# A change to a kernel

A Trainium2 kernel in raw Bass. Each change is traced through the code before it is run; then its result is given, and at the end why.

## The inputs

From the reference program:

~~~python
kernel_name = 'mk_prb_d4_jaxref_r8_2caa55'
~~~

The reference program's inputs, by name, type and shape:

~~~text
L0_attn_x: float32 [1, 2048, 128]
L0_attn_ln_g: float32 [128]
L0_attn_ln_b: float32 [128]
L0_attn_W_in: float32 [128, 512]
L0_attn_conv_w: float32 [256, 4]
L0_attn_conv_b: float32 [256]
L0_attn_W_x: float32 [256, 40]
L0_attn_W_dt: float32 [8, 256]
L0_attn_b_dt: float32 [256]
L0_attn_A_log: float32 [256, 16]
L0_attn_Dskip: float32 [256]
L0_attn_W_out: float32 [256, 128]
L0_ffn_w_gate: float32 [352, 128]
L0_ffn_w_up: float32 [352, 128]
L0_ffn_w_down: float32 [128, 352]
L1_attn_Wq: float32 [128, 128]
L1_attn_bq: float32 [128]
L1_attn_Wk: float32 [128, 128]
L1_attn_bk: float32 [128]
L1_attn_Wv: float32 [128, 128]
L1_attn_bv: float32 [128]
L1_attn_Wa: float32 [128, 1]
L1_attn_ba: float32 [1]
L1_attn_Wb: float32 [128, 1]
L1_attn_bb: float32 [1]
L1_attn_Wg: float32 [128, 128]
L1_attn_bg: float32 [128]
L1_attn_Wo: float32 [128, 128]
L1_attn_bo: float32 [128]
L1_ffn_router_w: float32 [8, 128]
L1_ffn_W1: float32 [8, 128, 512]
L1_ffn_b1: float32 [8, 512]
L1_ffn_W2: float32 [8, 512, 128]
L1_ffn_b2: float32 [8, 128]
L2_attn_Wq: float32 [128, 128]
L2_attn_bq: float32 [128]
L2_attn_Wk: float32 [128, 128]
L2_attn_bk: float32 [128]
L2_attn_Wv: float32 [128, 128]
L2_attn_bv: float32 [128]
L2_ffn_w_gate: int32 [384, 128]
L2_ffn_w_up: int32 [384, 128]
L2_ffn_w_down: int32 [128, 384]
L3_attn_Wq: float32 [128, 128]
L3_attn_bq: float32 [128]
L3_attn_Wk: float32 [128, 128]
L3_attn_bk: float32 [128]
L3_attn_Wv: float32 [128, 128]
L3_attn_bv: float32 [128]
L3_attn_Wo: float32 [128, 128]
L3_attn_bo: float32 [128]
L3_attn_m: float32 [16]
L3_ffn_w_gate: int32 [384, 128]
L3_ffn_w_up: int32 [384, 128]
L3_ffn_w_down: int32 [128, 384]
~~~

## The kernel

This version passes the check below. Parts that the changes do not touch are left out, as marked.

~~~python
import numpy as np
import concourse.bass as bass
from concourse import mybir
from contextlib import ExitStack
F32 = mybir.dt.float32
BF16 = mybir.dt.bfloat16
I32 = mybir.dt.int32
U32 = mybir.dt.uint32
ALU = mybir.AluOpType
ACT = mybir.ActivationFunctionType
AX = mybir.AxisListType
P = 128
T = 2048
TILES = T // P
BLK = 512
NBLK = T // BLK
TPB = BLK // P
LN_EPS = 1e-5
class Phase:
# ... lines 20 to 27 left out
    def sb(self, name, shape, dt=F32):
        return self.stack.enter_context(self.nc.sbuf_tensor(f"{self.name}_{name}", shape, dt))
    def sem(self, name):
        handle = self.nc.alloc_semaphore(f"{self.name}_{name}")
        Phase.semaphores.append(handle)
        return handle
# ... lines 34 to 39 left out
def blk(b):
    return bass.ts(b, BLK)
def layer_norm_phase(nc, S, name, add, out_f, pad, src=None, dst_t=None, gain=None, plus=False, arrived=None, also=None):
# ... lines 43 to 54 left out
                def _(pool):
                    also.gpsimd(pool)
                @block.sync
                def _(sp):
                    also.sync(sp)
# ... lines 60 to 123 left out
    def __init__(self, nc, S, ph, bank_turn, fetch=None):
        self.nc, self.S, self.bank_turn, self.fetch, self.add = nc, S, bank_turn, fetch, S.chained
# ... lines 126 to 200 left out
        self.nc, self.S, self.W, self.layers, self.banks = nc, S, W, layers, banks
        self.raw = ph.sb("raw", [P, len(layers), 3, HT, P], I32)
        self.wf = ph.sb("wf", [P, len(layers), 3, HT, P])
        self.loaded, self.cast, self.turned, self.copied = (ph.sem(n) for n in ("w_loaded", "w_cast", "w_turned", "w_copied"))
# ... lines 205 to 231 left out
            def _(sp):
                weights.sync(sp)
            @block.vector
            def _(dve):
                weights.vector(dve)
            @block.tensor
            def _(pe):
                weights.tensor(pe)
            @block.scalar
            def _(act):
                weights.scalar(act)
class IntFfn:
    def __init__(self, nc, S, layer, ph, banks, dst):
        self.nc, self.S, self.dst = nc, S, dst
        self.gate, self.up, self.out = banks
# ... lines 247 to 249 left out
        self.gate_done, self.up_done, self.silu_done, self.hid_done, self.down_done, self.stored = (
            ph.sem(n) for n in ("gate_done", "up_done", "silu_done", "hid_done", "down_done", "ffn_stored"))
    def tensor(self, pe, n):
# ... lines 253 to 256 left out
        self.nc.tensor.matmul(self.gate[:, :], self.wguT[:, 0, bass.ts(f, P)], x, start=True, stop=True).then_inc(self.gate_done, 1)
# ... lines 258 to 267 left out
    def scalar(self, act, n):
# ... lines 269 to 271 left out
        self.nc.scalar.activation(self.sg[n % 2][:, :], self.gate[:, :], ACT.Silu).then_inc(self.silu_done, 1)
# ... lines 273 to 279 left out
    def vector_out(self, dve, b):
        dve.wait_ge(self.down_done, b + 1)
        self.nc.vector.tensor_copy(self.dst[:, blk(b)], self.out[:, :]).then_inc(self.stored, 1)
DI, DS, DC, DR = 256, 16, 4, 8
JT = DI // P
# ... lines 285 to 290 left out
def fp4_quantize(nc, dve, src, dst, tmp, done, n0):
    amax, scale, inv, a, c = tmp
    n = n0
    def step(ins):
        nonlocal n
        n = n + 1
        ins.then_inc(done, 1)
        dve.wait_ge(done, n)
    wide = lambda s: s.unsqueeze(2).broadcast_to(list(src.shape))
    step(nc.vector.tensor_reduce(amax, src, AX.X, ALU.max, apply_absolute_value=True))
# ... lines 301 to 307 left out
    nc.vector.tensor_tensor(dst, a, wide(scale), ALU.mult).then_inc(done, 1)
    return n + 1
def fp4_scale(nc, dve, src, tmp, steps, ready, n):
    amax, scale, inv, a, c = tmp
    wide = lambda v: v.unsqueeze(2).broadcast_to(list(src.shape))
# ... lines 313 to 321 left out
def fp4_round(nc, pool, tmp, steps, ready, n):
    amax, scale, inv, a, c = tmp
    nc.gpsimd.tensor_tensor(a, a, c, ALU.add).then_inc(steps, 1)
    pool.wait_ge(steps, 2 * n + 1)
    nc.gpsimd.tensor_tensor(a, a, c, ALU.subtract).then_inc(steps, 1)
    pool.wait_ge(steps, 2 * n + 2)
    nc.gpsimd.tensor_tensor(a, a, scale.unsqueeze(2).broadcast_to(list(a.shape)), ALU.mult).then_inc(ready, 1)
def layer0_phases(nc, S, W):
    with Phase(nc, "l0") as big:
        XM = big.sb("XM", [P, DC - 1 + T])
        UC = big.sb("UC", [P, JT, T])
# ... lines 333 to 351 stand in the diff
        g_col, b_col = cols[:, 0:1], cols[:, 1:2]
        conv_b = [cols[:, 2 + j:3 + j] for j in range(JT)]
# ... lines 354 to 366 stand in the diff
                def load(dst, src):
                    sp.dma_start(dst, src).then_inc(loaded, 16)
                for i, w in enumerate(("ln_g", "ln_b")):
                    sp.dma_start(cols[:, i:i + 1], W["L0_attn_" + w].rearrange("(p a) -> p a", a=1)).then_inc(ln_loaded, 16)
                sp.wait_ge(zeroed, 2)
                for i, w in enumerate(("w_gate", "w_up")):
                    src = W["L0_ffn_" + w]
                    load(wraw[:, 3 * i * P:(3 * i + 2) * P].rearrange("p (f d) -> p f d", f=2),
                         src[0:2 * P, :].rearrange("(f p) d -> p f d", p=P))
                    load(wraw[0:FF0 - 2 * P, (3 * i + 2) * P:(3 * i + 3) * P], src[2 * P:FF0, :])
# ... lines 377 to 379 left out
                load(wx[:, :, :], W["L0_attn_W_x"].rearrange("(j p) c -> p j c", p=P))
                load(wdt[:, :], W["L0_attn_W_dt"])
                load(wout[:, :, :], W["L0_attn_W_out"].rearrange("(j p) c -> p j c", p=P))
                load(alog[:, :, :], W["L0_attn_A_log"].rearrange("(j p) s -> p j s", p=P))
                for i, w in enumerate(("conv_b", "b_dt", "Dskip")):
# ... lines 385 to 387 left out
                sp.wait_ge(ln_loaded, 32)
            @staticmethod
            def gpsimd(pool):
                nc.gpsimd.memset(wraw[96:P, 2 * P:3 * P], 0.0).then_inc(zeroed, 1)
# ... lines 392 to 408 stand in the diff
            cw_wide, expd, prepared = (ph.sem(n) for n in ("cw_wide", "expd", "prepared"))
            with ph.block() as block:
                @block.scalar
                def _(act):
                    nc.scalar.activation(alog[:, :, :], alog[:, :, :], ACT.Exp).then_inc(expd, 1)
                @block.tensor
                def _(pe):
                    for h in range(2):
                        last = nc.tensor.matmul(S.bank[h][:, :], S.ones[0:1, :], cw[0:1, h * BLK:(h + 1) * BLK],
                                                start=True, stop=True)
                    last.then_inc(cw_wide, 1)
                @block.vector
                def _(dve):
                    dve.wait_ge(cw_wide, 1)
                    for k in range(DC):
# ... lines 424 to 443 stand in the diff
            quant, turned = ph.sem("quant"), ph.sem("turned")
            nq = TPB * P // Q16
            xq = lambda b: S.TMPT[:, bass.ts(b, TPB), :].rearrange("p k (n q) -> p (k n) q", q=Q16)
            small = [[ph.sb(f"x{n}{i}", [P, nq]) for n in ("am", "sc", "in")] for i in range(2)]
# ... lines 448 to 457 stand in the diff
                        pool.wait_ge(x_scaled, b + 1)
                        fp4_round(nc, pool, tx(b), x_round, xq_ready, b)
                        if b:
                            pool.wait_ge(dt_ready, b)
                            nc.gpsimd.tensor_tensor(DTU[:, :, blk(b - 1)], DT[:, :, blk(b - 1)], UC[:, :, blk(b - 1)], ALU.mult)
                @block.tensor
                def _(pe):
                    def conv(b, j):
                        if b:
                            pe.wait_ge(uz_free, 4 * b)
                        for k in range(DC):
                            last = nc.tensor.matmul(S.bank[j][:, :], wins[:, k, j * P:(j + 1) * P],
                                                    XM[:, b * BLK + k:b * BLK + k + BLK], start=(k == 0), stop=(k == DC - 1))
                        last.then_inc(uz_done, 1)
                    for j in range(JT):
                        conv(0, j)
                    for b in range(NBLK):
                        for j in range(JT):
                            nc.tensor.matmul(S.bank[2 + j][:, :], win[:, DI + j * P:DI + (j + 1) * P],
# ... lines 477 to 502 stand in the diff
                            n = min(P, FF0 - f * P)
                            last = nc.tensor.transpose(S.bank[2 + i][:, f * P:f * P + P],
                                                       wraw[:, (3 * i + f) * P:(3 * i + f + 1) * P], S.ident[:, :])
                        last.then_inc(turned, 1)
                    for f in range(FT0):
                        n = min(P, FF0 - f * P)
                        last = nc.tensor.transpose(S.bank[4][0:n, f * P:(f + 1) * P], down[:, f * P:f * P + n], S.ident[:, :])
                    last.then_inc(turned, 1)
                @block.scalar
                def _(act):
                    def silu_u(b, j):
                        act.wait_ge(uz_done, 4 * b + j + 1)
                        nc.scalar.activation(UC[:, j, blk(b)], S.bank[j][:, :], ACT.Silu, bias=conv_b[j]).then_inc(uz_free, 1)
                    silu_u(0, 0)
                    silu_u(0, 1)
                    for b in range(NBLK):
                        for j in range(JT):
# ... lines 520 to 526 stand in the diff
                        if b:
                            act.wait_ge(dt_ready, b)
                        nc.scalar.activation(ey[:, :, :], xd[:, :, :], ACT.Exp).then_inc(ex_done, 1)
                        if b + 1 < NBLK:
                            silu_u(b + 1, 1)
                        act.wait_ge(ex_done, b + 1)
                        nc.scalar.activation(lny[:, :, :], ey[:, :, :], ACT.Ln, bias=S.one_col[:, 0:1]).then_inc(ln_done, 1)
                    for i in range(2):
                        act.wait_ge(turned, i + 1)
                        nc.scalar.activation(wgT[:, i, :], S.bank[2 + i][:, 0:FF0], ACT.Copy)
                    act.wait_ge(turned, 3)
                    nc.scalar.activation(wdT[:, 0:2, :], S.bank[4][:, 0:2 * P].rearrange("p (f d) -> p f d", f=2), ACT.Copy)
                    nc.scalar.activation(wdT[0:96, 2, :], S.bank[4][0:96, 2 * P:3 * P], ACT.Copy)
                @block.vector
                def _(dve):
                    def x_part(b):
                        if b >= 2:
                            dve.wait_ge(xq_ready, b - 1)
                        fp4_scale(nc, dve, S.XNT[:, bass.ts(b, TPB), :].rearrange("p k (n q) -> p (k n) q", q=Q16), tx(b), x_steps, x_scaled, b)
                    x_part(0)
# ... lines 547 to 565 stand in the diff
                        last.then_inc(clipped, 1)
                        if b + 1 < NBLK:
                            x_part(b + 1)
                        dve.wait_ge(ex_done, b + 1)
                        nc.vector.tensor_scalar(ser[:, :, :], ey[:, :, :], 1.0 / 3.0, -0.5, ALU.mult, ALU.add).then_inc(series, 1)
                        dve.wait_ge(series, 4 * b + 1)
                        nc.vector.tensor_tensor(ser[:, :, :], ser[:, :, :], ey[:, :, :], ALU.mult).then_inc(series, 1)
                        dve.wait_ge(series, 4 * b + 2)
                        nc.vector.scalar_tensor_tensor(ser[:, :, :], ser[:, :, :], 1.0, ey[:, :, :], ALU.add, ALU.mult).then_inc(series, 1)
                        dve.wait_ge(series, 4 * b + 3)
                        dve.wait_ge(ln_done, b + 1)
                        nc.vector.scalar_tensor_tensor(ser[:, :, :], lny[:, :, :], DT_SMALL, ser[:, :, :], ALU.add, ALU.min).then_inc(series, 1)
                        dve.wait_ge(series, 4 * b + 4)
                        for j in range(JT):
                            last = nc.vector.scalar_tensor_tensor(DT[:, j, blk(b)], S.bank[6 + j][:, :], b_dt[j], ser[:, j, :], ALU.add, ALU.max)
                        last.then_inc(dt_ready, 1)
# ... lines 582 to 711 stand in the diff
            nh = UT * FF0 // Q16
            small = [[ph.sb(f"h{n}{i}", [P, nh]) for n in ("am", "sc", "in")] for i in range(SETS)]
            wide_ = [[ph.sb(f"h{n}{i}", [P, nh, Q16]) for n in ("a", "c")] for i in range(SETS)]
            th = lambda u: [v[:, :] for v in small[u % SETS]] + [v[:, :, :] for v in wide_[u % SETS]]
            xqT = DT[:, 0, :]
# ... lines 717 to 719 left out
            (x_turned, xqT_ready, gu_done, silu_done, hid_done, h_steps, h_scaled, h_round, hq_ready, h_turned, hqT_ready, out_done,
             out_ready) = (
                ph.sem(n) for n in ("x_turned", "xqT_ready", "gu_done", "silu_done", "hid_done", "h_steps", "h_scaled", "h_round", "hq_ready",
                                    "h_turned", "hqT_ready", "out_done", "out_ready"))
            BG, BT, BX, BO = S.bank[0:4], S.bank[4:6], S.bank[6], S.bank[7]
            unit = lambda u: slice(u * UW, (u + 1) * UW)
            bt = lambda f: BT[f // 2][:, (f % 2) * UW:(f % 2 + 1) * UW]
            with ph.block() as block:
# ... lines 728 to 746 left out
                def _(pool):
                    for u in range(NU):
                        pool.wait_ge(h_scaled, u + 1)
                        fp4_round(nc, pool, th(u), h_round, hq_ready, u)
                @block.tensor
                def _(pe):
# ... lines 753 to 767 left out
                    def turn(u):
# ... lines 769 to 797 left out
                def _(act):
                    def silus(u):
                        b = u * UT // TPB
                        if u * UT % TPB == 0:
                            act.wait_ge(x_turned, b + 1)
                            nc.scalar.activation(xqT[:, blk(b)], BX[:, :], ACT.Copy).then_inc(xqT_ready, 1)
# ... lines 804 to 832 left out
CAP = -(-T * 5 // (NE * 4))
NORM_EPS = 1e-12
SLOTS = (NE - 1) * CAP
# ... lines 836 to 838 left out
def layer1_phases(nc, S, W):
    with Phase(nc, "l1") as big:
# ... lines 841 to 843 left out
        row = lambda w: w.rearrange("(a p) -> a p", a=1)
        with Phase(nc, "l1at") as att:
# ... lines 846 to 850 left out
            with Phase(nc, "l1p") as ph:
# ... lines 852 to 858 left out
                    ph.sem(n) for n in ("loaded", "zeroed", "rw_turned", "w_ready", "wide", "bwide_ready", "kv_done", "biased",
                                        "qg_done", "qg_ready"))
                LOADS = 13
                class Meanwhile:
# ... lines 863 to 878 left out
                    def gpsimd(pool):
# ... lines 880 to 883 left out
                        nc.gpsimd.affine_select(out=upto[:, :], in_=upto[:, :], compare_op=ALU.is_ge, fill=0.0, base=0,
                                                pattern=[[1, P]], channel_multiplier=-1).then_inc(made, 1)
# ... lines 886 to 888 left out
                        for l in range(LEVELS):
# ... lines 890 to 893 left out
                            for base, cm, st in ((0, 1, -2 * s), (s - 1, -1, 2 * s)):
                                n += 1
                                pool.wait_ge(made, n)
                                nc.gpsimd.affine_select(out=both, in_=both, compare_op=ALU.is_ge, fill=0.0, base=base,
                                                        pattern=[[st, P // (2 * s)], [0, 2 * s]], channel_multiplier=cm).then_inc(made, 1)
# ... lines 899 to 919 left out
                    def _(act):
                        for n in range(2 * NBLK):
                            i, b = divmod(n, NBLK)
                            act.wait_ge(qg_done, n + 1)
                            nc.scalar.activation((QT, GT)[i][:, blk(b)], S.bank[n % 2][:, :], (ACT.Identity, ACT.Sigmoid)[i],
                                                 bias=bqg[:, i:i + 1]).then_inc(qg_ready, 1)
                    @block.vector
                    def _(dve):
                        dve.wait_ge(rw_turned, 1)
                        nc.vector.tensor_copy(wt[:, KVC - NE:KVC], S.bank[7][:, 0:NE]).then_inc(w_ready, 1)
                        dve.wait_ge(wide, 1)
                        nc.vector.tensor_copy(bwide[:, :], S.bank[6][:, 0:KVC]).then_inc(bwide_ready, 1)
                        dve.wait_ge(bwide_ready, 1)
                        for t in range(CH):
                            dve.wait_ge(kv_done, t + 1)
                            nc.vector.tensor_tensor(KVA[:, t, :], S.bank[2 + t % 4][:, 0:KVC], bwide[:, :], ALU.add).then_inc(biased, 1)
# ... lines 936 to 957 left out
                    def _(sp):
                        ffn_weights.sync(sp)
                    @block.gpsimd
                    def _(pool):
                        for t in range(CH):
                            nc.gpsimd.indirect_dma_start(out=E.gx, out_offset=bass.IndirectOffsetOnAxis(ap=E.slot[:, t:t + 1], axis=0),
                                                         in_=S.XNT[:, t, :], in_offset=None).then_inc(E.scattered, 16)
# ... lines 965 to 1223 left out
                    ph.sem(n) for n in ("loaded", "zeroed", "u_done", "ut_done", "u_ready", "ut_ready", "s_done", "st_new", "ss_new", "p_done",
                                        "p_ready", "o_done", "og_ready", "y_done"))
                with ph.block() as block:
                    @block.sync
                    def _(sp):
                        sp.dma_start(wo[:, :], W["L1_attn_Wo"]).then_inc(loaded, 16)
                        sp.dma_start(bo[:, :], col(W["L1_attn_bo"])).then_inc(loaded, 16)
                        fetch_rows(sp, S, E)
                    @block.gpsimd
                    def _(pool):
                        nc.gpsimd.memset(ST[0][:, :], 0.0)
                        nc.gpsimd.memset(SS[0][:, :], 0.0).then_inc(zeroed, 1)
                        add_expert_zero(nc, pool, S, E)
# ... lines 1237 to 1323 left out
def fetch_rows(sp, S, E):
    full, rest = divmod(SLOTS, P)
# ... lines 1326 to 1336 left out
class ExpertZero:
    def __init__(self, nc, S, E, ph, first, count, banks):
        self.nc, self.S, self.E, self.first, self.count = nc, S, E, first, count
        self.up_bank, self.out_bank = banks[0:2], banks[2:4]
        self.hid = [ph.sb(f"hid{i}", [P, FE, BLK]) for i in range(2)]
        self.h_done, self.h_ready, self.y_done, self.y_ready = (ph.sem(n) for n in ("h_done", "h_ready", "y_done", "y_ready"))
    def tensor_up(self, pe, j):
        b, f = divmod(j, FE)
        at = self.S.XPAD + (self.first + b) * BLK
# ... lines 1346 to 1365 left out
def route_phase(nc, S, W, KVA, E):
        with Phase(nc, "l1r") as ph:
# ... lines 1368 to 1376 left out
            before = ph.sb("before", [P, P])
# ... lines 1378 to 1397 left out
            with ph.block() as block:
# ... lines 1399 to 1417 left out
                def _(pool):
# ... lines 1419 to 1427 left out
                    nc.gpsimd.affine_select(out=before[:, :], in_=before[:, :], compare_op=ALU.is_gt, fill=0.0, base=0,
                                            pattern=[[1, P]], channel_multiplier=-1).then_inc(made, 1)
# ... lines 1430 to 1468 left out
                def _(dve):
                    n = 0
                    def step(ins):
                        nonlocal n
                        n += 1
                        ins.then_inc(steps, 1)
                        dve.wait_ge(steps, n)
# ... lines 1476 to 1502 left out
                    for j in range(CH):
                        if j >= 2:
                            dve.wait_ge(ranked, j - 1)
                        a, lo, hi, p = ahead[j % 2], j * P, (j + 1) * P, prob[:, j:j + 1]
# ... lines 1507 to 1527 left out
def experts_phase(nc, S, W, E):
        with Phase(nc, "l1x") as ph:
# ... lines 1530 to 1535 left out
            wide = lambda q: min(BLK, SLOTS - q * BLK)
            tiles = [(k * P, min(P, CAP - k * P)) for k in range(CT)]
            with ph.block() as block:
                @block.sync
                def _(sp):
                    for e in range(1, NE):
                        sp.wait_ge(ys_ready, 2 * e)
                        at = (e - 1) * CAP
                        sp.dma_start(E.gy[at:at + (CT - 1) * P, :].rearrange("(n p) d -> p n d", p=P), ys[:, e - 1, 0:CT - 1, :]).then_inc(E.stored, 16)
                        sp.dma_start(E.gy[at + (CT - 1) * P:at + CAP, :], ys[0:tiles[-1][1], e - 1, CT - 1, :]).then_inc(E.stored, 16)
                @block.gpsimd
                def _(pool):
                    pool.wait_ge(E.stored, E.stores)
# ... lines 1549 to 1582 left out
                def _(act):
                    for q in range(0, GROUPS, 2):
                        act.wait_ge(x_turned, q + 1)
                        nc.scalar.activation(XG[:, q * BLK:q * BLK + wide(q)], S.bank[q][:, 0:wide(q)], ACT.Copy).then_inc(xg_act, 1)
                    for e in range(1, NE):
                        if e >= 3:
                            act.wait_ge(y_done, e - 2)
                        for f in (0, 2):
                            act.wait_ge(h_done, (e - 1) * FE + f + 1)
                            nc.scalar.activation(hid[e % 2][:, f, :], S.bank[f][:, 0:CAP], ACT.Relu, bias=E.b1[:, e * FE + f:e * FE + f + 1]).then_inc(h_act, 1)
# ... lines 1593 to 1617 left out
def layer2_phases(nc, S, W):
    if not S.chained:
        int_ffn_weights(nc, S, W, 2)
    with Phase(nc, "l2a") as ph:
# ... lines 1622 to 1636 left out
            ph.sem(n) for n in ("loaded", "mask_made", "qkv_done", "qkv_ready", "scored", "masked", "mx_ready", "shifted",
                                "ex_ready", "tot_ready", "rtot_ready", "pr_ready", "pr_turned", "pT_ready", "o_done", "o_ready"))
# ... lines 1639 to 1646 left out
        with ph.block() as block:
            @block.sync
            def _(sp):
                for i, n in enumerate("qkv"):
                    sp.dma_start(wqkv[:, i, :], W["L2_attn_W" + n]).then_inc(loaded, 16)
                    sp.dma_start(bias[:, i:i + 1], col(W["L2_attn_b" + n])).then_inc(loaded, 16)
            @block.gpsimd
            def _(pool):
# ... lines 1655 to 1657 left out
                for n, (m, base, cm, st) in enumerate(steps):
                    pool.wait_ge(mask_made, n + 1)
                    nc.gpsimd.affine_select(out=mask[:, m, :], in_=mask[:, m, :], compare_op=ALU.is_ge, fill=NEG, base=base,
                                            pattern=[[0, 3], [st, P]], channel_multiplier=cm).then_inc(mask_made, 1)
                for n, (m, base, st) in enumerate(((0, -REACH, 1), (2, P - 1 - REACH, -1))):
                    pool.wait_ge(mask_made, n + 3)
                    nc.gpsimd.affine_select(out=mask[:, m, :], in_=mask[:, m, :], compare_op=ALU.is_ge, fill=NEG, base=base,
                                            pattern=[[st, P]], channel_multiplier=0).then_inc(mask_made, 1)
# ... lines 1666 to 1813 left out
HEADS, HD = 16, 8
L2_EPS = 1e-12
def layer3_phases(nc, S, W):
    if not S.chained:
        int_ffn_weights(nc, S, W, 3)
    with Phase(nc, "l3a") as ph:
# ... lines 1820 to 1840 left out
            ph.sem(n) for n in ("loaded", "mrep_done", "wide", "small", "heads_made", "bwide_done", "qkv_done", "biased", "squared", "summed", "rooted",
                                "clipped", "rn_ready", "normed", "q_turned", "qhT_ready", "kv_done", "kvT_ready", "m2_done", "m2_ready", "o_done"))
        row = lambda w: w.rearrange("(a p) -> a p", a=1)
# ... lines 1844 to 1848 left out
        with ph.block() as block:
            @block.sync
            def _(sp):
                for i, n in enumerate("qkv"):
                    sp.dma_start(wqkv[:, i, :], W["L3_attn_W" + n]).then_inc(loaded, 16)
                    sp.dma_start(brow[0:1, bass.ts(i, P)], row(W["L3_attn_b" + n])).then_inc(loaded, 16)
                sp.dma_start(wo[:, :], W["L3_attn_Wo"]).then_inc(loaded, 16)
                sp.dma_start(bo[:, :], W["L3_attn_bo"].rearrange("(p a) -> p a", a=1)).then_inc(loaded, 16)
                sp.dma_start(mrow[0:1, :], row(W["L3_attn_m"])).then_inc(loaded, 16)
            @block.gpsimd
            def _(pool):
                nc.gpsimd.memset(heads[:, :, :], 1.0).then_inc(heads_made, 1)
                for n, (base, cm, st) in enumerate(((0, 1, -HD), (HD - 1, -1, HD))):
                    pool.wait_ge(heads_made, n + 1)
                    nc.gpsimd.affine_select(out=heads[:, :, :], in_=heads[:, :, :], compare_op=ALU.is_ge, fill=0.0, base=base,
                                            pattern=[[st, HEADS], [0, HD]], channel_multiplier=cm).then_inc(heads_made, 1)
# ... lines 1865 to 2006 left out
    S = Shared()
    Phase.semaphores = []
    with Phase(nc, "all") as ph:
        S.bank = [ph.stack.enter_context(nc.psum_tensor(f"bank{i}", [P, 512], F32)) for i in range(8)]
        S.XPAD = 2
        S.chained = CHAINED
        S.X = ph.sb("X", [P, TILES, P])
        S.XNT = ph.sb("XNT", [P, TILES, P])
        S.TMPT = ph.sb("TMPT", [P, TILES, P])
        S.XF = ph.sb("XF", [P, T + 2 * S.XPAD])
        S.OUTF = ph.sb("OUTF", [P, T])
        S.ident = ph.sb("ident", [P, P])
        S.ones = ph.sb("ones", [P, P])
        S.eps = ph.sb("eps", [P, 1])
        S.one_col = S.ones
        S.ffn = {layer: (ph.sb(f"wguT{layer}", [P, 2, HID]), ph.sb(f"wdT{layer}", [P, HT, P])) for layer in FFN_LAYERS}
        S.slot = ph.sb("slot", [P, TILES], U32)
        S.gy = nc.dram_tensor("gy", (SLOTS + T, P), F32, kind="Internal").ap()
        S.x_loaded = [ph.sem(f"x_loaded{b}") for b in range(NBLK)]
# ... lines 2026 to 2028 left out
            def _(sp):
                for b in range(NBLK):
                    sp.dma_start(S.X[:, bass.ts(b, TPB), :], W["L0_attn_x"].rearrange("a (n p) d -> p (a n) d", p=P)[:, bass.ts(b, TPB), :]).then_inc(S.x_loaded[b], 16)
                if not CHAINED:
                    for b in range(NBLK):
                        sp.wait_ge(S.x_loaded[b], 16)
            @block.gpsimd
            def _(pool):
                nc.gpsimd.memset(S.ident[:, :], 0.0).then_inc(const, 1)
                nc.gpsimd.memset(S.ones[:, :], 1.0)
                nc.gpsimd.memset(S.eps[:, :], LN_EPS)
                nc.gpsimd.memset(S.XF[:, 0:S.XPAD], 0.0)
                nc.gpsimd.memset(S.XF[:, S.XPAD + T:], 0.0)
                pool.wait_ge(const, 1)
                nc.gpsimd.affine_select(out=S.ident[:, :], in_=S.ident[:, :], compare_op=ALU.not_equal, fill=1.0,
                                        base=0, pattern=[[-1, P]], channel_multiplier=1).then_inc(const, 1)
# ... lines 2045 to 2051 left out
            def _(pe):
                for b in range(NBLK):
                    for k in range(TPB):
                        last = nc.tensor.transpose(S.bank[b][:, bass.ts(k, P)], S.OUTF[:, bass.ts(b * TPB + k, P)], S.ident[:, :])
                    last.then_inc(turned, 1)
            @block.vector
            def _(dve):
                for b in range(NBLK):
                    dve.wait_ge(turned, b + 1)
                    nc.vector.tensor_tensor(S.X[:, bass.ts(b, TPB), :], S.X[:, bass.ts(b, TPB), :],
                                            S.bank[b][:, :].rearrange("p (k d) -> p k d", k=TPB), ALU.add).then_inc(summed, 1)
            @block.sync
            def _(sp):
                tokens = out.rearrange("a (n p) d -> p (a n) d", p=P)
                for b in range(NBLK):
                    sp.wait_ge(summed, b + 1)
                    sp.dma_start(tokens[:, bass.ts(b, TPB), :], S.X[:, bass.ts(b, TPB), :]).then_inc(stored, 16)
                sp.wait_ge(stored, 16 * NBLK)
def kernel(**inputs):
# ... lines 2071 to 2074 left out
    for name, value in inputs.items():
        a = np.ascontiguousarray(value)
        arrays[f"in_{name}"] = a
        W[name] = nc.dram_tensor(f"in_{name}", a.shape, mybir.dt.from_np(a.dtype), kind="ExternalInput").ap()
# ... lines 2079 to 2082 left out
~~~

## The check

Each version is built for the chip and then run in the instruction-level simulator with its race detector on. The run must end, and the outputs must be finite and agree with the reference within bounds. A version can fail by a data race, a semaphore race, a deadlock, NaN or inf, wrong values, a read of memory that it has not written, or a refusal by the build. The simulator fills memory that was never written with NaN and refuses most reads of bytes that still belong to an earlier tile. The race detector takes semaphore waits and drains, with what follows from them, as order. Queue order serves between TensorE's matmuls and transposes, except in the row-tile case below; on another engine it does not order a compute instruction's write after an earlier compute instruction's read, whatever the distance. It also counts as data races, when nothing orders them, two engines on one PSUM bank and 32-partition quadrant, reads included; two matmuls from different row tiles of one tiling mode into one bank and quadrant; and two Pool instructions in which different Q7 cores both read or both write the same 16 partitions, the cores being counted from each operand's start partition. A wait on an engine's compute instruction covers its earlier compute instructions. Most reads of SBUF or PSUM bytes last written under another tensor's name are refused, padding included.

## Change 1, to the kernel above

~~~diff
--- before.py
+++ after.py
@@ -333,19 +333,17 @@
         ZS = big.sb("ZS", [P, JT, T])
         DT = big.sb("DT", [P, JT, T])
         DTU = big.sb("DTU", [P, JT, T])
-        BC3 = big.sb("BC3", [96, T], BF16)
+        DBC = big.sb("DBC", [DR + 2 * DS, T])
         win = big.sb("win", [P, 2 * DI])
         wins = big.sb("wins", [P, DC, DI])
         cw = big.sb("cw", [1, DI * DC])
         wx = big.sb("wx", [P, JT, DR + 2 * DS])
-        wx3 = big.sb("wx3", [P, JT, 96])
         wdt = big.sb("wdt", [DR, DI])
         wout = big.sb("wout", [P, JT, P])
         cols = big.sb("cols", [P, 2 + 3 * JT])
         alog = big.sb("alog", [P, JT, DS])
         negA = big.sb("negA", [P, JT, DS])
         diagD = big.sb("diagD", [P, JT, P])
-        sel = big.sb("sel", [96, 2 * DS, P], BF16)
         wraw = big.sb("wraw", [P, 9 * P])
         wgT = big.sb("wgT", [P, 2, FF0])
         wdT = big.sb("wdT", [P, FT0, P])
@@ -354,13 +352,10 @@
         b_dt = [cols[:, 4 + j:5 + j] for j in range(JT)]
         dskip = [cols[:, 6 + j:7 + j] for j in range(JT)]
         down = wraw[:, 6 * P:6 * P + FF0]
-        loaded, zeroed, sel_made = (big.sem(n) for n in ("loaded", "zeroed", "sel_made"))
+        c_rows = nc.dram_tensor("c_rows", (DS, T), F32, kind="Internal").ap()
+        loaded, zeroed = (big.sem(n) for n in ("loaded", "zeroed"))
         ln_loaded = big.sem("ln_loaded")
         LOADS = 17
-        def select(pool, q):
-            pool.wait_ge(sel_made, q + 1)
-            nc.gpsimd.affine_select(out=sel[:, :, :], in_=sel[:, :, :], compare_op=ALU.not_equal, fill=1.0, base=-32 * q,
-                                    pattern=[[-1, 2 * DS], [0, P]], channel_multiplier=1).then_inc(sel_made, 1)
         class Meanwhile:
             @staticmethod
             def sync(sp):
@@ -392,17 +387,13 @@
                 nc.gpsimd.memset(wraw[96:P, 5 * P:6 * P], 0.0).then_inc(zeroed, 1)
                 pool.wait_ge(zeroed, 2)
                 nc.gpsimd.memset(XM[:, 0:DC - 1], 0.0).then_inc(zeroed, 1)
-                nc.gpsimd.memset(wx3[:, :, :], 0.0).then_inc(zeroed, 1)
-                nc.gpsimd.memset(sel[:, :, :], 0.0).then_inc(sel_made, 1)
-                select(pool, 0)
-                select(pool, 1)
         class Selectors:
             @staticmethod
             def sync(sp):
                 sp.wait_ge(loaded, 16 * LOADS)
             @staticmethod
             def gpsimd(pool):
-                select(pool, 2)
+                pass
         layer_norm_phase(nc, S, "l0n1", None, None, 0, plus=True, arrived=S.x_loaded, also=Meanwhile)
         layer_norm_phase(nc, S, "l0n2", None, XM, DC - 1, src=S.XNT, dst_t=S.TMPT, gain=(g_col, b_col), also=Selectors)
         with Phase(nc, "l0w") as ph:
@@ -424,20 +415,16 @@
                         for h in range(2):
                             wide = S.bank[h][:, :].rearrange("p (d k) -> p d k", k=DC)[:, :, k]
                             nc.vector.tensor_tensor(wins[:, k, h * P:(h + 1) * P], win[:, h * P:(h + 1) * P], wide, ALU.mult)
-                    for r in range(3):
-                        nc.vector.tensor_copy(wx3[:, :, 32 * r:32 * r + 2 * DS], wx[:, :, DR:DR + 2 * DS])
                     for j in range(JT):
                         nc.vector.tensor_scalar(diagD[:, j, :], S.ident[:, :], dskip[j], None, ALU.mult)
                     dve.wait_ge(expd, 1)
                     nc.vector.tensor_scalar(negA[:, :, :], alog[:, :, :], -1.0, None, ALU.mult).then_inc(prepared, 1)
                     dve.wait_ge(prepared, 1)
         with Phase(nc, "l0p") as ph:
-            dtr = ph.sb("dtr", [DR, T])
             xd = ph.sb("xd", [P, JT, BLK])
             ey = ph.sb("ey", [P, JT, BLK])
             lny = ph.sb("lny", [P, JT, BLK])
             ser = ph.sb("ser", [P, JT, BLK])
-            rest = ph.sb("rest", [96, BLK])
             nw = (6 * P + FF0) // Q16
             tmp = [ph.sb(n, [P, nw])[:, :] for n in ("amax", "scale", "inv")] + \
                   [ph.sb(n, [P, nw, Q16])[:, :, :] for n in ("a", "c")]
@@ -448,10 +435,16 @@
             xc = [ph.sb(f"xc{i}", [P, nq, Q16]) for i in range(2)]
             tx = lambda b: [v[:, :] for v in small[b % 2]] + [xq(b), xc[b % 2][:, :, :]]
             x_steps, x_scaled, x_round, xq_ready = (ph.sem(n) for n in ("x_steps", "x_scaled", "x_round", "xq_ready"))
-            uz_done, uz_free, dbc_done, dtr_done, split, dt_done, clipped, ex_done, ln_done, series, dt_ready = (
-                ph.sem(n) for n in ("uz_done", "uz_free", "dbc_done", "dtr_done", "split", "dt_done", "clipped",
+            uz_done, uz_free, dbc_done, dbc_ready, c_stored, dt_done, clipped, ex_done, ln_done, series, dt_ready = (
+                ph.sem(n) for n in ("uz_done", "uz_free", "dbc_done", "dbc_ready", "c_stored", "dt_done", "clipped",
                                     "ex_done", "ln_done", "series", "dt_ready"))
             with ph.block() as block:
+                @block.sync
+                def _(sp):
+                    for b in range(NBLK):
+                        sp.wait_ge(dbc_ready, b + 1)
+                        sp.dma_start(c_rows[:, blk(b)], DBC[DR + DS:DR + 2 * DS, blk(b)]).then_inc(c_stored, 16)
+                    sp.wait_ge(c_stored, 16 * NBLK)
                 @block.gpsimd
                 def _(pool):
                     for b in range(NBLK):
@@ -477,26 +470,23 @@
                                              XM[:, DC - 1 + b * BLK:DC - 1 + (b + 1) * BLK],
                                              start=True, stop=True).then_inc(uz_done, 1)
                         pe.wait_ge(uz_free, 4 * b + 2)
-                        if b:
-                            pe.wait_ge(split, 5 * b)
-                            pe.wait_ge(dtr_done, b)
+                        if b >= 2:
+                            pe.wait_ge(dbc_ready, b - 1)
                         for j in range(JT):
-                            nc.tensor.matmul(S.bank[4][0:DR, :], wx[:, j, 0:DR], UC[:, j, blk(b)], start=(j == 0), stop=(j == JT - 1))
-                        for j in range(JT):
-                            last = nc.tensor.matmul(S.bank[5][0:96, :], wx3[:, j, :], UC[:, j, blk(b)], start=(j == 0), stop=(j == JT - 1))
+                            last = nc.tensor.matmul(S.bank[4 + b % 2][0:DR + 2 * DS, :], wx[:, j, :], UC[:, j, blk(b)], start=(j == 0), stop=(j == JT - 1))
                         last.then_inc(dbc_done, 1)
                         if b + 1 < NBLK:
                             conv(b + 1, 0)
-                        pe.wait_ge(dtr_done, b + 1)
+                        pe.wait_ge(dbc_ready, b + 1)
                         if b:
                             pe.wait_ge(dt_ready, b)
                         for j in range(JT):
-                            last = nc.tensor.matmul(S.bank[6 + j][:, :], wdt[:, j * P:(j + 1) * P], dtr[:, blk(b)], start=True, stop=True)
+                            last = nc.tensor.matmul(S.bank[6 + j][:, :], wdt[:, j * P:(j + 1) * P], DBC[0:DR, blk(b)], start=True, stop=True)
                         last.then_inc(dt_done, 1)
                         if b + 1 < NBLK:
                             conv(b + 1, 1)
                     pe.wait_ge(uz_free, 4 * NBLK)
-                    pe.wait_ge(dtr_done, NBLK)
+                    pe.wait_ge(dbc_ready, NBLK)
                     pe.wait_ge(quant, 9)
                     for i in range(2):
                         for f in range(FT0):
@@ -520,7 +510,7 @@
                             act.wait_ge(uz_done, 4 * b + 3 + j)
                             nc.scalar.activation(ZS[:, j, blk(b)], S.bank[2 + j][:, :], ACT.Silu).then_inc(uz_free, 1)
                         act.wait_ge(dbc_done, b + 1)
-                        nc.scalar.activation(dtr[:, blk(b)], S.bank[4][0:DR, :], ACT.Copy).then_inc(dtr_done, 1)
+                        nc.scalar.activation(DBC[:, blk(b)], S.bank[4 + b % 2][0:DR + 2 * DS, :], ACT.Copy).then_inc(dbc_ready, 1)
                         if b + 1 < NBLK:
                             silu_u(b + 1, 0)
                         act.wait_ge(clipped, b + 1)
@@ -547,19 +537,6 @@
                     w3 = wraw[:, 0:6 * P + FF0].rearrange("p (n q) -> p n q", q=Q16)
                     fp4_quantize(nc, dve, w3, w3, tmp, quant, 0)
                     for b in range(NBLK):
-                        dve.wait_ge(dbc_done, b + 1)
-                        n = 5 * b
-                        nc.vector.tensor_copy(BC3[:, blk(b)], S.bank[5][0:96, :]).then_inc(split, 1)
-                        for i, lo in enumerate((32, 64)):
-                            dve.wait_ge(split, n + 1 + 2 * i)
-                            for q in range(lo, 96, 32):
-                                src = S.bank[5][q:q + 32, :] if i == 0 else rest[q:q + 32, :]
-                                last = nc.vector.tensor_tensor(rest[q:q + 32, :], src, BC3[q:q + 32, blk(b)], ALU.subtract)
-                            last.then_inc(split, 1)
-                            dve.wait_ge(split, n + 2 + 2 * i)
-                            for q in range(lo, 96, 32):
-                                last = nc.vector.tensor_copy(BC3[q:q + 32, blk(b)], rest[q:q + 32, :])
-                            last.then_inc(split, 1)
                         dve.wait_ge(dt_done, b + 1)
                         for j in range(JT):
                             last = nc.vector.tensor_scalar(xd[:, j, :], S.bank[6 + j][:, :], b_dt[j], 20.0, ALU.add, ALU.min)
@@ -582,130 +559,116 @@
                     dve.wait_ge(dt_ready, NBLK)
                     nc.vector.tensor_tensor(DTU[:, :, blk(NBLK - 1)], DT[:, :, blk(NBLK - 1)], UC[:, :, blk(NBLK - 1)], ALU.mult)
         with Phase(nc, "l0s") as ph:
-            bu = [ph.sb(f"bu{i}", [P, JT, BLK]) for i in range(2)]
-            decay = [ph.sb(f"decay{i}", [P, JT, BLK]) for i in range(2)]
-            h = [ph.sb(f"h{i}", [P, JT, BLK]) for i in range(2)]
-            cs = [ph.sb(f"cs{i}", [P, BLK]) for i in range(4)]
-            hc = [ph.sb(f"hc{i}", [P, JT, BLK]) for i in range(2)]
-            hlast = ph.sb("hlast", [P, JT, DS])
-            bank_b, bank_c, bank_y = S.bank[0:2], S.bank[2:4], S.bank[4:6]
-            b_wide, c_wide, bu_ready, c_ready, decay_ready, h_ready, hc_ready, y_added, saved, gated = (
-                ph.sem(n) for n in ("b_wide", "c_wide", "bu_ready", "c_ready", "decay_ready", "h_ready", "hc_ready",
-                                    "y_added", "saved", "gated"))
-            H0 = 2 * JT
-            HC0 = 4
-            QUAD = 4
-            LAST = NBLK * DS - 1
-            wide = lambda c: c.unsqueeze(1).broadcast_to([P, JT, BLK])
+            HB = T // 2
+            STEPS = 2 * DS
+            RING, CRING = 3, 4
+            h = [ph.sb(f"h{i}", [P, JT, HB]) for i in range(RING)]
+            decay = [ph.sb(f"decay{i}", [P, JT, HB]) for i in range(2)]
+            hc = [ph.sb("hc0", [P, JT, HB])[:, :, :], XM[:, 0:T].rearrange("p (j t) -> p j t", j=JT)]
+            carry = ph.sb("carry", [P, JT, DS])
+            cs = [S.OUTF[:, 0:HB], S.OUTF[:, HB:T], S.XF[:, S.XPAD:S.XPAD + HB], S.XF[:, S.XPAD + HB:S.XPAD + T]]
+            bank_y = lambda j, i: S.bank[4 + 2 * j + i]
+            b_wide, bu_ready, decay_ready, h_ready, carried, hc_ready, y_added, gated = (
+                ph.sem(n) for n in ("b_wide", "bu_ready", "decay_ready", "h_ready", "carried", "hc_ready", "y_added", "gated"))
+            c_loaded = [ph.sem(f"c_loaded{i}") for i in range(CRING)]
+            half = lambda k: slice(k // DS * HB, (k // DS + 1) * HB)
             with ph.block() as block:
+                @block.sync
+                def _(sp):
+                    for k in range(STEPS):
+                        if k >= CRING:
+                            sp.wait_ge(hc_ready, k - CRING + 1)
+                        sp.dma_start(cs[k % CRING], c_rows[k % DS:k % DS + 1, half(k)].broadcast_to([P, HB])).then_inc(c_loaded[k % CRING], 16)
                 @block.tensor
                 def _(pe):
-                    def add_y(n, e, stop):
-                        pe.wait_ge(hc_ready, n + 1 + HC0)
+                    def spread(k):
+                        row = S.ident[0:DR + 2 * DS, DR + k % DS:DR + k % DS + 1].broadcast_to([DR + 2 * DS, P])
+                        if k >= 2:
+                            pe.wait_ge(bu_ready, k - 1)
+                        for i in range(2):
+                            at = k // DS * HB + i * BLK
+                            last = nc.tensor.matmul(S.bank[2 * (k % 2) + i][:, :], row, DBC[:, at:at + BLK], start=True, stop=True)
+                        last.then_inc(b_wide, 1)
+                    spread(0)
+                    spread(1)
+                    for k in range(STEPS):
+                        if k % DS == 0:
+                            if k:
+                                pe.wait_ge(gated, k // DS)
+                            for j in range(JT):
+                                for i in range(2):
+                                    at = k // DS * HB + i * BLK
+                                    nc.tensor.matmul(bank_y(j, i)[:, :], diagD[:, j, :], UC[:, j, at:at + BLK], start=True, stop=False)
+                        if k + 2 < STEPS:
+                            spread(k + 2)
+                        pe.wait_ge(hc_ready, k + 1)
                         for j in range(JT):
-                            last = nc.tensor.matmul(bank_y[j][:, :], S.ident[:, :], hc[e][:, j, :], start=False, stop=stop)
+                            for i in range(2):
+                                last = nc.tensor.matmul(bank_y(j, i)[:, :], S.ident[:, :], hc[k % 2][:, j, i * BLK:(i + 1) * BLK],
+                                                        start=False, stop=(k % DS == DS - 1))
                         last.then_inc(y_added, 1)
-                    def spread(s, b, e):
-                        nc.tensor.matmul(bank_b[e][:, :], sel[:, s, :], BC3[:, blk(b)], start=True, stop=True).then_inc(b_wide, 1)
-                        nc.tensor.matmul(bank_c[e][:, :], sel[:, s + DS, :], BC3[:, blk(b)], start=True, stop=True).then_inc(c_wide, 1)
-                    def step(n, b, e, add, after, stop=False):
-                        if after:
-                            if not isinstance(n, int) or n:
-                                pe.wait_ge(bu_ready, n)
-                                pe.wait_ge(c_ready, n)
-                            spread(*after, 1 - e)
-                        if add:
-                            add_y(n - 2, e, stop)
-                    spread(0, 0, 0)
-                    for b in range(NBLK):
-                        for e in range(2):
-                            step(b * DS + e, b, e, b > 0, (e + 1, b), stop=(e == 1))
-                        if b:
-                            pe.wait_ge(gated, b)
-                        for j in range(JT):
-                            nc.tensor.matmul(bank_y[j][:, :], diagD[:, j, :], UC[:, j, blk(b)], start=True, stop=False)
-                        with pe.Fori(1, DS // 2 - 1) as half:
-                            for e in range(2):
-                                step(half * 2 + (b * DS + e), b, e, True, (half * 2 + (e + 1), b))
-                        step(b * DS + DS - 2, b, 0, True, (DS - 1, b))
-                        step(b * DS + DS - 1, b, 1, True, (0, b + 1) if b + 1 < NBLK else None)
-                    for e in range(2):
-                        add_y(LAST - 1 + e, e, e == 1)
                 @block.scalar
                 def _(act):
-                    def step(n, s, b, q):
-                        e = q % 2
+                    def forget(k, j):
+                        if k >= 2:
+                            act.wait_ge(h_ready, JT * (k - 2) + j + 1)
+                        nc.scalar.activation(decay[k % 2][:, j, :], DT[:, j, half(k)], ACT.Exp,
+                                             scale=negA[:, j, k % DS:k % DS + 1]).then_inc(decay_ready, 1)
+                    for k in range(2):
                         for j in range(JT):
-                            act.wait_ge(h_ready, n * JT + (j + 1))
-                            nc.scalar.activation(decay[e][:, j, :], DT[:, j, blk(b)], ACT.Exp,
-                                                 scale=negA[:, j, bass.ds(s, 1)]).then_inc(decay_ready, 1)
-                        act.wait_ge(c_wide, n + 1)
-                        act.wait_ge(hc_ready, n + 1)
-                        nc.scalar.activation(cs[q][:, :], bank_c[e][:, :], ACT.Copy).then_inc(c_ready, 1)
-                    for b in range(NBLK):
-                        with act.Fori(0, DS // QUAD) as turn:
-                            for q in range(QUAD):
-                                step(turn * QUAD + (b * DS + q), turn * QUAD + q, b, q)
+                            forget(k, j)
+                    for k in range(STEPS):
+                        for j in range(JT):
+                            if k + 2 < STEPS:
+                                forget(k + 2, j)
+                        if k < DS:
+                            act.wait_ge(h_ready, JT * (k + 1))
+                            nc.scalar.activation(carry[:, :, k:k + 1], h[k % RING][:, :, HB - 1:HB], ACT.Copy).then_inc(carried, 1)
                 @block.gpsimd
                 def _(pool):
-                    def step(n, q):
-                        e = q % 2
-                        pool.wait_ge(c_ready, n + 1)
-                        pool.wait_ge(h_ready, n * JT + (JT + H0))
-                        if not isinstance(n, int) or n >= 2:
-                            pool.wait_ge(y_added, n - 1)
-                        nc.gpsimd.tensor_tensor(hc[e][:, :, :], h[e][:, :, :], wide(cs[q][:, :]), ALU.mult).then_inc(hc_ready, 1)
-                    nc.gpsimd.memset(hc[0][:, 0, 0:1], 0.0).then_inc(hc_ready, HC0)
-                    for b in range(NBLK):
-                        if b == 0:
-                            for q in range(QUAD):
-                                step(q, q)
-                        with pool.Fori(1 if b == 0 else 0, DS // QUAD) as turn:
-                            for q in range(QUAD):
-                                step(turn * QUAD + (b * DS + q), q)
+                    for k in range(STEPS):
+                        pool.wait_ge(c_loaded[k % CRING], 16 * (k // CRING + 1))
+                        pool.wait_ge(h_ready, JT * (k + 1))
+                        if k >= 2:
+                            pool.wait_ge(y_added, k - 1)
+                        nc.gpsimd.tensor_tensor(hc[k % 2][:, :, :], h[k % RING][:, :, :], cs[k % CRING].unsqueeze(1).broadcast_to([P, JT, HB]),
+                                                ALU.mult).then_inc(hc_ready, 1)
                 @block.vector
                 def _(dve):
-                    nc.vector.memset(hlast[:, :, :], 0.0).then_inc(h_ready, H0)
-                    def input_of(n, b, e):
-                        dve.wait_ge(b_wide, n + 1)
-                        if not isinstance(n, int) or n >= 2:
-                            dve.wait_ge(h_ready, n * JT + (H0 - JT))
-                        nc.vector.tensor_tensor(bu[e][:, :, :], DTU[:, :, blk(b)], wide(bank_b[e][:, :]), ALU.mult).then_inc(bu_ready, 1)
-                    def scan(n, s, b, e, j):
-                        dve.wait_ge(decay_ready, n * JT + (j + 1))
-                        nc.vector.tensor_tensor_scan(h[e][:, j, :], decay[e][:, j, :], bu[e][:, j, :],
-                                                     hlast[:, j, bass.ds(s, 1)], ALU.mult, ALU.add).then_inc(h_ready, 1)
-                    def step(n, s, b, e, before, after):
-                        dve.wait_ge(bu_ready, n + 1)
-                        dve.wait_ge(hc_ready, n + (HC0 - 1))
-                        if not isinstance(n, int) or n >= 2:
-                            dve.wait_ge(saved, n - 1)
-                        scan(n, s, b, e, 0)
-                        if after is not None:
-                            input_of(n + 1, after, 1 - e)
-                        if before is not None:
-                            if after is None:
-                                dve.wait_ge(h_ready, n * JT + H0)
-                            nc.vector.tensor_scalar(hlast[:, :, bass.ds(before, 1)], h[1 - e][:, :, BLK - 1:BLK], 1.0, None, ALU.mult).then_inc(saved, 1)
-                        scan(n, s, b, e, 1)
-                    def gate(b):
-                        dve.wait_ge(y_added, (b + 1) * DS)
+                    def input_of(k):
+                        dve.wait_ge(b_wide, k + 1)
+                        if k >= RING:
+                            dve.wait_ge(hc_ready, k - RING + 1)
+                            dve.wait_ge(carried, min(k - RING + 1, DS))
+                        for i in range(2):
+                            at = k // DS * HB + i * BLK
+                            last = nc.vector.tensor_tensor(h[k % RING][:, :, bass.ts(i, BLK)], DTU[:, :, at:at + BLK],
+                                                           S.bank[2 * (k % 2) + i][:, :].unsqueeze(1).broadcast_to([P, JT, BLK]), ALU.mult)
+                        last.then_inc(bu_ready, 1)
+                    def scan(k, j):
+                        dve.wait_ge(bu_ready, k + 1)
+                        dve.wait_ge(decay_ready, JT * k + j + 1)
+                        if k >= DS:
+                            dve.wait_ge(carried, k - DS + 1)
+                        before = carry[:, j, k % DS:k % DS + 1] if k >= DS else 0.0
+                        nc.vector.tensor_tensor_scan(h[k % RING][:, j, :], decay[k % 2][:, j, :], h[k % RING][:, j, :],
+                                                     before, ALU.mult, ALU.add).then_inc(h_ready, 1)
+                    def gate(n):
+                        dve.wait_ge(y_added, (n + 1) * DS)
                         for j in range(JT):
-                            last = nc.vector.tensor_tensor(ZS[:, j, blk(b)], bank_y[j][:, :], ZS[:, j, blk(b)], ALU.mult)
+                            for i in range(2):
+                                at = n * HB + i * BLK
+                                last = nc.vector.tensor_tensor(ZS[:, j, at:at + BLK], bank_y(j, i)[:, :], ZS[:, j, at:at + BLK], ALU.mult)
                         last.then_inc(gated, 1)
-                    dve.wait_ge(h_ready, H0)
-                    input_of(0, 0, 0)
-                    for b in range(NBLK):
-                        step(b * DS, 0, b, 0, DS - 1 if b else None, b)
-                        step(b * DS + 1, 1, b, 1, 0, b)
-                        if b:
-                            gate(b - 1)
-                        with dve.Fori(1, DS // 2 - 1) as half:
-                            for e in range(2):
-                                step(half * 2 + (b * DS + e), half * 2 + e, b, e, half * 2 + (e - 1), b)
-                        step(b * DS + DS - 2, DS - 2, b, 0, DS - 3, b)
-                        step(b * DS + DS - 1, DS - 1, b, 1, DS - 2, b + 1 if b + 1 < NBLK else None)
-                    gate(NBLK - 1)
+                    input_of(0)
+                    for k in range(STEPS):
+                        scan(k, 0)
+                        if k + 1 < STEPS:
+                            input_of(k + 1)
+                        scan(k, 1)
+                        if k == DS + 1:
+                            gate(0)
+                    gate(1)
         with Phase(nc, "l0f") as ph:
             UT = 2
             NU, UW, SETS = TILES // UT, UT * P, 3
~~~

### Trace

**Step 1. The hunks.**
- Buffers: `BC3`, `wx3` and `sel` go. `DBC` [40, T] fp32 arrives.
- Semaphores and DRAM: `sel_made` and `select` go. The internal DRAM tensor `c_rows` [16, T] arrives.
- Meanwhile and Selectors: the `wx3` and `sel` memsets and the selections go, and `gpsimd` becomes `pass`.
- `l0w`: the `wx3` copies go.
- `l0p` storage and names: `dtr` and `rest` go. `dbc_ready` and `c_stored` replace `dtr_done` and `split`. A sync block stores the C rows.
- `l0p` PE: one 40-row product into bank `4 + b % 2`; dt is read from `DBC[0:DR]`.
- `l0p` ACT copies to `DBC`; the DVE split into three bf16 parts goes.
- `l0s` is rewritten: halves of 1024 columns, 32 steps, a ring of 3 `h`, 2 `decay`, `hc` (one of them in `XM`), and 4 `cs` slots in `S.OUTF` and `S.XF`. Banks 0-3 serve the spread and banks 4-7 serve y.

**Step 2. Space.** `big` gains 8192 bytes and loses 4096 + 8192 + 768. `l0s` now holds 24576 (`h`) + 16384 (`decay`) + 8192 (`hc0`) + 128, which is 49280 against about 41088 before. The net change in that phase is 8192 - 4864 = 3328 bytes of growth. The full total cannot be formed because `HID`, `FF0` and `FFN_LAYERS` are not printed. The growth is small, so nothing printed points to an overflow.

**Step 3. Pool setup.** Does a wait still count the removed increments? The printed waits on `zeroed` ask for 2, and the two `wraw` memsets meet them. The `XM` memset follows `pool.wait_ge(zeroed, 2)`, so the different core mapping of the operands starting at partition 96 is ordered. `sel_made` has no remaining printed wait.

**Step 4. `l0p`, banks 4 and 5.** Trip b=0 writes bank 4, b=1 bank 5, and b=2 bank 4 again after `dbc_ready` >= 1, which is the copy of b=0. At b=3 the wait is for 2, the copy of b=1. ACT copies all 40 rows after `dbc_done` b+1, and PE reads `DBC[0:DR]` after `dbc_ready` b+1. The final transposes into bank 4 follow `pe.wait_ge(dbc_ready, NBLK)`.

DVE loses its `dbc_done` wait. What did it cover? Only bank 5 and `BC3`. Its next wait, `dt_done` b+1, follows PE's wait for `uz_free` 4b+2, so `UC` is also ordered. No hole is found here.

**Step 5. `c_rows`.** SP stores `DBC[24:40]` for each block after `dbc_ready` b+1 and ends on `sp.wait_ge(c_stored, 64)`, the full sum of four DMAs. The Trainium skill's DMA page says that only the full completion count means the data has landed; this wait asks for exactly that. SP itself then issues the loads from `c_rows`, so every byte is written before the first read.

**Step 6. Operands of the spread.** The stationary operand is `ident[0:40, 8+s]` repeated over 128 columns, the moving one is `DBC[:, at:at+512]`, and the output is one full bank. K=40 on both sides and both start at partition 0. The result is row 8+s on all partitions, which is the B row. C rows start at 24 and match `DR + DS`. Banks 0-3 receive only these matmuls, so no mix of row tiles arises there.

**Step 7. `cs` ring.** Step k=4 reuses slot 0 after `hc_ready` >= 1, the product of step 0. Pool waits for 16*(4//4+1) = 32 on `c_loaded[0]`. Only one DMA per slot semaphore is in flight, because its predecessor was consumed through `hc_ready`. The writes leave the pads of `XF` alone.

**Step 8. `h`, `decay` and `hc` rings.** `input_of(3)` overwrites `h[0]` after `hc_ready` 1 and `carried` 1, so both the Pool and ACT readers of step 0 are done. `forget(2, j)` waits for `h_ready` j+1, the scan (0, j). `hc[0]` at k=2 waits for `y_added` 1. Each scan waits for `bu_ready` k+1 and `decay_ready` 2k+j+1. In the second half, scan(16) waits for `carried` 1. All reuse is ordered.

**Step 9. First trips for progress.** PE issues spread(0) and spread(1), so `b_wide`=2. DVE runs input_of(0), scan(0,0), input_of(1) (needs `b_wide` 2) and scan(0,1). PE trip 0 writes the diagonal terms, then spread(2) after `bu_ready` 1, so `b_wide`=3, then waits for `hc_ready` 1. DVE trip 1 needs `b_wide` 3 for input_of(2). In a middle trip k=8, DVE's input_of(9) needs `b_wide` 10. PE trip 7 supplies it with spread(9), after `hc_ready` 7. The pipeline moves.

**Step 10. The half boundary, DS=16.** Can PE and DVE both pass the gate? PE trip 15 issues spread(17), making `b_wide`=18, then adds hc of step 15, making `y_added`=16. PE trip 16 has `k % DS == 0` and `k` nonzero, so it first executes `pe.wait_ge(gated, k // DS)`, asking for gated >= 1. Only afterwards come the diagonal matmuls and `spread(k + 2)`, that is spread(18), which would make `b_wide`=19.

DVE trip 16 runs scan(16,0), then input_of(17), which needs `b_wide` 18 and has it, then scan(16,1). The test `k == DS + 1` is false at 16. DVE trip 17 runs scan(17,0), then `input_of(18)`, whose first line is `dve.wait_ge(b_wide, k + 1)`, asking for 19. `gate(0)` comes after that and after scan(17,1) on the same queue.

So PE waits for `gated`=1, which only gate(0) increments. gate(0) stands behind a wait for `b_wide`=19, which only spread(18) gives, and spread(18) stands behind PE's wait.

**Step 11. Is there another source?** `gated` is incremented only by `last.then_inc(gated, 1)` in `gate`, and `b_wide` only in `spread`. Two preliminary spreads plus trips 0 to 15 give 2+16 = 18, one short of 19. The engines' instruction streams do not reorder past a semaphore wait. The cycle closes on every schedule, since no timing enters the counts. Pool can finish steps 16 and 17 at most, ACT then waits for more `h_ready`, and SP waits for `hc_ready`.

**Step 12. Weighing.** The setup, the projection phase and the first half of the scan show no race, unwritten read or illegal operand in the printed lines. The certain fault is the wait cycle at the boundary of the two halves: PE at trip 16 on `gated` 1, DVE at trip 17 on `b_wide` 19. The forecast is a deadlock in `l0s`.

Verdict before the run: it deadlocks (chance of passing: 2 in 100).

### Result

The version deadlocked.

~~~text
DeadlockException: Deadlock detected!
simulate(): machine quiescent with 52 timeline(s) still parked — deadlock:
  core 0 I-1158: parked on SemWait { wait: SyncWait { sync_type: semaphore, id: 150, ant_name: Some("l0s_h_ready"), wait_mode: sem_ge_imm, wait_value: Some(36), wait_reg: None }, receive_overhead_ns: 8 }
  core 0 I-1277: parked on SemWait { wait: SyncWait { sync_type: semaphore, id: 150, ant_name: Some("l0s_h_ready"), wait_mode: sem_ge_imm, wait_value: Some(36), wait_reg: None }, receive_overhead_ns: 8 }
  core 0 I-1531: parked on SemWait { wait: SyncWait { sync_type: semaphore, id: 147, ant_name: Some("l0s_b_wide"), wait_mode: sem_ge_imm, wait_value: Some(19), wait_reg: None }, receive_overhead_ns: 11 }
[cut]
~~~

## Trying a fix

Step 10 found this. `l0s_b_wide` at 19 is DVE's `input_of(18)`; `l0s_h_ready` at 36 fits both Pool's step 17 and ACT's `forget(19, 1)`; PE's `gated` wait is cut. `gate(0)` must precede `input_of(18)`; `k == DS + 1` puts it one trip late.

~~~diff
--- before.py
+++ after.py
@@ -667,5 +667,5 @@
                             input_of(k + 1)
                         scan(k, 1)
-                        if k == DS + 1:
+                        if k == DS:
                             gate(0)
                     gate(1)
~~~

`gate(0)` now follows `scan(16, 1)`. Its wait for `y_added` 16 needs only PE trip 15, whose `hc_ready` 16 needs `h_ready` 32, already given. `gated` 1 then frees `spread(18)` before DVE asks for 19. Banks 4-7 stay untouched by PE until the gate ends. No count or space changes. The remaining risk is a fault that the deadlock hid: wrong values in the second half, or a left-out later use of `XM`, `S.XF` or `S.OUTF`. Chance of passing: 85 in 100.

The patched version passed the check.

The pass confirms that moving `gate(0)` to k=16 ends the wait cycle and that no further fault shows in the simulator; the patched version was not run on a chip. The patch cures the fault with no new wait. In the new order `scan(17, 0)`, `input_of(18)` and `scan(17, 1)` stand behind the wait for `y_added` 16. By the counts, putting PE's `spread(k + 2)` ahead of the `gated` wait would also end the cycle.

## Why change 1 failed

The rule comes from the code: no instruction passes a wait on its own stream, so an increment that stands behind a wait cannot serve the engine that must release that wait before that engine has released it. Before the change, PE issued the spread of step 2 of a block ahead of its `gated` wait, so DVE could run `step` 1 and reach `gate(b - 1)`. A chip would hang too: the Trainium skill's page on debugging hangs lists unsatisfiable semaphore waits as a cause.

The trace in hindsight. The forecast was right and its cause is the real one. Steps 10 and 11 decided it, and their counts of `b_wide`, `gated` and `y_added` hold.

One statement in step 11 is false: "Pool can finish steps 16 and 17 at most". Pool step 17 waits for `h_ready` 2*18 = 36, while DVE stops at 2*17+1 = 35, so Pool finishes step 16 and parks in 17, which agrees with the message.

Step 2 could not form the full space total. Since the program built and ran, and the repair adds no storage, that doubt is settled. Step 3 rested on printed `zeroed` waits only. The patched version bears out the ring, `c_rows` and bank checks in the simulator; that settles nothing about the chip.

To carry over. When a software pipeline issues producers ahead and a boundary wait is added between halves, count at that boundary which look-ahead increment the waiting engine has yet to issue, and check whether the engine that must release it needs that increment first.
